# A change to a kernel

A Trainium2 kernel in raw Bass. Each change is traced through the code before it is run; then its result is given, and at the end why.

## The inputs

From the reference program:

~~~python
kernel_name = 'mk_dlrm_tower_d1_rec_r8_64daf3'
~~~

The reference program's inputs, by name, type and shape:

~~~text
r_dense_output: float32 [2048, 128]
ids: int32 [2048, 26]
tbl_0: float32 [12500, 128]
tbl_1: float32 [1250, 128]
tbl_2: float32 [125000, 128]
tbl_3: float32 [1000, 128]
tbl_4: float32 [12500, 128]
tbl_5: float32 [1000, 128]
tbl_6: float32 [1000, 128]
tbl_7: float32 [1000, 128]
tbl_8: float32 [1000, 128]
tbl_9: float32 [1250, 128]
tbl_10: float32 [1250, 128]
tbl_11: float32 [1000, 128]
tbl_12: float32 [12500, 128]
tbl_13: float32 [12500, 128]
tbl_14: float32 [1250, 128]
tbl_15: float32 [1000, 128]
tbl_16: float32 [12500, 128]
tbl_17: float32 [12500, 128]
tbl_18: float32 [1000, 128]
tbl_19: float32 [1250, 128]
tbl_20: float32 [1000, 128]
tbl_21: float32 [12500, 128]
tbl_22: float32 [1250, 128]
tbl_23: float32 [12500, 128]
tbl_24: float32 [1250, 128]
tbl_25: float32 [1250, 128]
W_top1: float32 [607, 512]
b_top1: float32 [512]
W_top2: float32 [512, 256]
b_top2: float32 [256]
W_top3: float32 [256, 1]
~~~

## The kernel

This version passes the check below.

~~~python
from contextlib import ExitStack
import concourse.bass as bass
import numpy as np
from concourse import mybir
P = 128
B, D = 2048, 128
TABLES = 26
SLOTS = TABLES + 1
TILES = B // P
PAIR = 2 * P
STEPS = B // PAIR
ONEHOT_TABLES = [3, 5, 6, 7, 8, 11, 15, 18, 20, 1]
ROWS_OF = {3: 1000, 5: 1000, 6: 1000, 7: 1000, 8: 1000, 11: 1000, 15: 1000, 18: 1000, 20: 1000, 1: 1250}
GATHERED = [t for t in range(TABLES) if t not in ONEHOT_TABLES]
ONE, GATH = len(ONEHOT_TABLES), len(GATHERED)
SLOT_TABLES = GATHERED + ONEHOT_TABLES
CHUNK_ROWS = 125
CHUNKS = [ROWS_OF[t] // CHUNK_ROWS for t in ONEHOT_TABLES]
CHUNK_BASE = [sum(CHUNKS[:u]) for u in range(ONE)]
ALL_CHUNKS = sum(CHUNKS)
HALVES = 2
HALF = [c // HALVES for c in CHUNKS]
ONEHOT_BUFFERS = 4
UNIT_HALVES = HALVES * ONE
GROUP = 4
GROUPS = [range(s, s + GROUP) for s in range(0, GATH, GROUP)]
assert GATH % GROUP == 0
NG = len(GROUPS)
FIRST_ONEHOT = 1 + GATH
SPAN = 32
SHARE = P // SPAN
QUADS = P // SHARE
HALF_QUADS = QUADS // 2
SIDE = SLOTS - 1
PAIRS = SLOTS * (SLOTS - 1) // 2
TWOS = SIDE // 2
FILLED = TWOS * (TWOS + 1)
COLUMNS = 3 * P // 2
LANES = 2 * QUADS
H1, H2 = 512, 256
N1 = H1 // P
TURNS = [list(range(m, min(m + 4, TWOS))) for m in range(0, TWOS, 4)]
NT = len(TURNS)
WORK = 3
PAIR_FILLS = [(0, 1), (2,)]
TURN_BANK = [(n + 1) % WORK for n in range(NT)]
PAIR_BANK = [2, 1]
H1_BANK = [0, 1]
H2_BANK, GRAM_BANK = 0, 2
SPLIT_PRODUCTS = [(0, 0), (1, 0), (0, 1)]
FIRST_STEPS = [(3, 0), (3, 1)] + [(k, n) for k in range(3) for n in (0, 1)]
FIRST_STEPS += [(k, n) for k in range(2) for n in (2, 3)] + [(k, n) for k in (3, 2) for n in (2, 3)]
AHEAD = 2
IN_EMB_T = 7
TURNS_ACT, TURNS_DVE = [n for n in range(NT) if n % 2 == 0], [n for n in range(NT) if n % 2]
def pair_base(m):
    return m * (m + 1)
def build(nc, dense_t, ids, ids_t, tables, w1, w2, b2, w3, y):
    f32, f32r, f16, i32 = mybir.dt.float32, mybir.dt.float32r, mybir.dt.float16, mybir.dt.int32
    ALU = mybir.AluOpType
    ACT = mybir.ActivationFunctionType
    ids_v = ids.rearrange("(p t) f -> p t f", t=TILES)
    ctx = ExitStack()
    with ctx:
        def sb(name, shape, dt=f32):
            return ctx.enter_context(nc.sbuf_tensor(name, shape, dt))
        def sem(name):
            return ctx.enter_context(nc.semaphore(name))
        emb = sb("emb", [P, 2, GATH, D])
        emb_t = sb("emb_t", [P, 2, P, SPAN])
        ids_sb = sb("ids_sb", [P, 2, TABLES], i32)
        dense_sb = sb("dense_sb", [P, PAIR])
        dense_in = sb("dense_in", [P, 2, PAIR], f32r)
        hi = sb("hi", [CHUNK_ROWS, ALL_CHUNKS, D], f32r)
        lo = sb("lo", [CHUNK_ROWS, ALL_CHUNKS, D], f32r)
        onehot = sb("onehot", [CHUNK_ROWS, ONEHOT_BUFFERS, max(HALF), PAIR], f32r)
        ids_b = sb("ids_b", [P, ONE, PAIR], i32)
        row_i = {c: sb(f"row_i{c}", [P, c], i32) for c in sorted(set(CHUNKS))}
        ident = sb("ident", [P, P])
        gram = sb("gram", [P, SIDE, 2, QUADS])
        pairs_home = sb("pairs", [P, max(SHARE * COLUMNS, max(CHUNKS) * D)])
        pairs = pairs_home[:, 0:SHARE * COLUMNS].rearrange("l (j c) -> l j c", j=SHARE)
        top_in = sb("top_in", [P, 4, 2, PAIR], f32r)
        w1_sb = [sb(f"w1_{part}", [P, 4, H1], f32r) for part in ("hi", "lo")]
        w2_sb = [sb(f"w2_{part}", [P, N1, H2], f32r) for part in ("hi", "lo")]
        w1_twice = sb("w1_twice", [P, H1])
        w3_sb = sb("w3_sb", [P, H2])
        b2_sb = sb("b2_sb", [P, H2])
        h2 = sb("h2", [P, 2, H2])
        y_pair = sb("y_pair", [P, 2])
        y_sb = sb("y_sb", [P, TILES])
        pairs_in = [top_in[:, 1:4, a, :] for a in range(2)]
        h1_in = [[top_in[:, k, a, :] for k in (1, 2, 0, 3)] for a in range(2)]
        gram_row = gram[:, :, :, :].rearrange("p g t q -> p (g t q)")
        pairs_row = pairs_home[:, :]
        w1_dense = h2[:, :, :].rearrange("p a n -> p (a n)")
        w1_raw = gram_row[:, 0:3 * H1].rearrange("p (k n) -> p k n", k=3)
        w2_raw = pairs_row[:, 0:N1 * H2].rearrange("p (k n) -> p k n", k=N1)
        whole = CHUNKS[0] * D
        homes = [emb_t[:, :, :, :].rearrange("p t s f -> p (t s f)")[:, k * whole:(k + 1) * whole] for k in range(IN_EMB_T)]
        homes += [emb[:, 1, :, :].rearrange("p s d -> p (s d)")[:, k * whole:(k + 1) * whole] for k in range(2)]
        homes.append(pairs_row)
        raw = [home[0:CHUNK_ROWS, 0:c * D].rearrange("p (c d) -> p c d", c=c) for home, c in zip(homes, CHUNKS)]
        rows_ps = ctx.enter_context(nc.psum_tensor("rows_ps", [P, 2, PAIR], f32))
        oh_ps = [ctx.enter_context(nc.psum_tensor(f"oh_ps{k}", [P, 2, PAIR], f32)) for k in range(2)]
        tr_ps = [ctx.enter_context(nc.psum_tensor(f"tr_ps{k}", [P, GROUP, P], f32)) for k in range(2)]
        row_f = {c: rows_ps[:, k, 0:c] for k, c in enumerate(row_i)}
        work_ps = [ctx.enter_context(nc.psum_tensor(f"work_ps{k}", [P, 4 * P], f32)) for k in range(WORK)]
        ids_ready = [sem(f"ids_ready{i}") for i in range(2)]
        gathered = [[sem(f"gathered{i}_{g}") for g in range(NG)] for i in range(2)]
        table_ready = [sem(f"table_ready{u}") for u in range(ONE)]
        ids_b_ready = [sem(f"ids_b_ready{k}") for k in range(ONE // 2)]
        dense_ready = sem("dense_ready")
        w1_ready = sem("w1_ready")
        w1_dense_ready = sem("w1_dense_ready")
        w2_ready = sem("w2_ready")
        vectors_ready = sem("vectors_ready")
        zeroed = sem("zeroed")
        consts_made = sem("consts_made")
        rows_made = sem("rows_made")
        pads_made = sem("pads_made")
        columns_made = sem("columns_made")
        hi_made = sem("hi_made")
        lo_made = sem("lo_made")
        w1_summed = sem("w1_summed")
        w_hi_made = sem("w_hi_made")
        w_lo_made = sem("w_lo_made")
        onehot_ready = sem("onehot_ready")
        onehot_used = sem("onehot_used")
        onehot_moved = sem("onehot_moved")
        transposed = sem("transposed")
        slots_moved = sem("slots_moved")
        dense_put = sem("dense_put")
        gram_ready = sem("gram_ready")
        gram_moved = sem("gram_moved")
        turned = sem("turned")
        pairs_act = sem("pairs_act")
        pairs_dve = sem("pairs_dve")
        pairs_turned = sem("pairs_turned")
        dense_hi_made = sem("dense_hi_made")
        dense_lo_made = sem("dense_lo_made")
        pairs_hi_made = sem("pairs_hi_made")
        pairs_lo_made = sem("pairs_lo_made")
        h1_ready = sem("h1_ready")
        h1_hi_made = sem("h1_hi_made")
        h1_lo_made = sem("h1_lo_made")
        h2_ready = sem("h2_ready")
        h2_biased = sem("h2_biased")
        h2_folded = sem("h2_folded")
        y_made = sem("y_made")
        y_stored = sem("y_stored")
        gather_begun, turn_begun = sem("gather_begun"), sem("turn_begun")
        LAST = STEPS - 1
        def turned_pairs(f):
            n = len(PAIR_FILLS[f])
            return work_ps[PAIR_BANK[f]][:, 0:n * PAIR].rearrange("k (j a q) -> k a j q", a=n, j=SHARE)
        def h1_parts(f):
            return [top_in[:, 1:3, a, :] if f == 0 else top_in[:, 0:4:3, a, :] for a in range(2)]
        block = ctx.enter_context(nc.Block())
        @block.sync
        def _(sp):
            def load_ids(tile, i):
                sp.dma_start(ids_sb[:, i:i + 1, :], ids_v[:, bass.ds(tile, 1), :]).then_inc(ids_ready[i], 16)
            def load_table(u):
                table = tables[ONEHOT_TABLES[u]].rearrange("(p c) d -> p c d", c=CHUNKS[u])
                for rows in (slice(0, 112), slice(112, CHUNK_ROWS)):
                    sp.dma_start(raw[u][rows, :, :], table[rows, :, :]).then_inc(table_ready[u], 16)
            def spread_ids(b, k):
                sp.dma_start(ids_b[:, 2 * k:2 * k + 2, :], ids_t[bass.ds(b, 1), 2 * k:2 * k + 2, :].to_broadcast([P, 2, PAIR]))\
                  .then_inc(ids_b_ready[k], 16)
            def load_dense(b):
                sp.dma_start(dense_sb[:, :], dense_t[:, bass.ds(b * PAIR, PAIR)]).then_inc(dense_ready, 16)
            load_ids(0, 0)
            for u in range(ONE):
                load_table(u)
                if u == 3:
                    load_ids(1, 1)
                if u % 2 and u + 1 < ONE:
                    spread_ids(0, (u + 1) // 2)
            load_dense(0)
            sp.dma_start(w1_raw, w1[D:D + 3 * P, :].rearrange("(k p) n -> p k n", p=P)).then_inc(w1_ready, 16)
            sp.dma_start(w1_dense, w1[0:D, :]).then_inc(w1_dense_ready, 16)
            sp.dma_start(w1_twice[:, :], w1[D + 3 * P:D + 3 * P + D, :]).then_inc(w1_dense_ready, 16)
            sp.dma_start(b2_sb[:, :], b2.rearrange("(a n) -> a n", a=1).to_broadcast([P, H2])).then_inc(vectors_ready, 16)
            sp.dma_start(w3_sb[:, :], w3.rearrange("(a n) o -> a (n o)", a=1).to_broadcast([P, H2]))\
              .then_inc(vectors_ready, 16)
            sp.wait_ge(lo_made, ONE)
            sp.dma_start(w2_raw, w2.rearrange("(k p) n -> p k n", p=P)).then_inc(w2_ready, 16)
            with sp.Fori(1, STEPS) as b:
                for k in range(2):
                    sp.wait_ge(onehot_ready, b * UNIT_HALVES + ((2 * k + 2) * HALVES - UNIT_HALVES))
                    spread_ids(b, k)
                for g in range(NG):
                    sp.wait_ge(gathered[0][g], b * (16 * GROUP))
                load_ids(b * 2, 0)
                for k in range(2, ONE // 2):
                    sp.wait_ge(onehot_ready, b * UNIT_HALVES + ((2 * k + 2) * HALVES - UNIT_HALVES))
                    spread_ids(b, k)
                for g in range(NG):
                    sp.wait_ge(gathered[1][g], b * (16 * GROUP))
                load_ids(b * 2 + 1, 1)
                sp.wait_ge(dense_put, b)
                sp.wait_ge(dense_lo_made, b)
                load_dense(b)
            sp.wait_ge(y_made, STEPS + 1)
            sp.dma_start(y.rearrange("(p t) o -> p (t o)", t=TILES), y_sb[:, :]).then_inc(y_stored, 16)
            sp.wait_ge(y_stored, 16)
        @block.gpsimd
        def _(pool):
            pool.memset(ident[:, :], 0.0).then_inc(zeroed, 1)
            for c in row_i:
                pool.iota(row_i[c][:, :], pattern=[[1, c]], base=0, channel_multiplier=c).then_inc(consts_made, 1)
            pool.wait_ge(zeroed, 1)
            pool.affine_select(out=ident[:, :], in_=ident[:, :], compare_op=ALU.not_equal, fill=1.0, base=0,
                               pattern=[[-1, P]], channel_multiplier=1).then_inc(consts_made, 1)
            def gather(i, g):
                for s in GROUPS[g]:
                    t = GATHERED[s]
                    pool.indirect_dma_start(
                        emb[:, i, s, :], None, tables[t],
                        bass.IndirectOffsetOnAxis(ap=ids_sb[:, i, t:t + 1], axis=0),
                    ).then_inc(gathered[i][g], 16)
            for i in range(2):
                pool.wait_ge(ids_ready[i], 16)
                for g in range(NG):
                    if i == 1 and g % 2 == 0:
                        pool.wait_ge(lo_made, IN_EMB_T + g // 2 + 1)
                        pool.sem_inc(gather_begun, 1)
                    gather(i, g)
            with pool.Fori(1, STEPS) as b:
                for i in range(2):
                    pool.wait_ge(ids_ready[i], b * 16 + 16)
                    for g in range(NG):
                        if g % 2 == 0:
                            pool.wait_ge(transposed, b * (2 * NG) + (i * NG + g + 2 - 2 * NG))
                            pool.sem_inc(gather_begun, 1)
                        gather(i, g)
        @block.scalar
        def _(act):
            act.dma_start(ids_b[:, 0:2, :], ids_t[0:1, 0:2, :].to_broadcast([P, 2, PAIR])).then_inc(ids_b_ready[0], 16)
            def table_hi(u):
                place = slice(CHUNK_BASE[u], CHUNK_BASE[u] + CHUNKS[u])
                act.wait_ge(table_ready[u], 32)
                act.activation(hi[:, place, :], raw[u], ACT.Copy).then_inc(hi_made, 1)
            def take_onehot(b, u):
                act.wait_ge(onehot_used, b * UNIT_HALVES + HALVES * (u + 1))
                act.activation(emb_t[:, :, :, FIRST_ONEHOT + u],
                               oh_ps[u % 2][:, 0, :].rearrange("d (t p) -> d t p", t=2), ACT.Copy)\
                   .then_inc(onehot_moved, 1)
            def put_dense(b):
                act.wait_ge(dense_ready, b * 16 + 16)
                act.activation(emb_t[:, :, :, 0], dense_sb[:, :].rearrange("d (t p) -> d t p", t=2), ACT.Copy)\
                   .then_inc(dense_put, 1)
            def dense_hi(b):
                act.activation(dense_in[:, 0, :], dense_sb[:, :], ACT.Copy).then_inc(dense_hi_made, 1)
            def take_slots(b, i, g):
                act.wait_ge(transposed, b * (2 * NG) + (i * NG + g + 1))
                act.activation(emb_t[:, i, :, 1 + GROUP * g:1 + GROUP * (g + 1)],
                               tr_ps[g % 2][:, :, :].rearrange("d f p -> d p f"), ACT.Copy).then_inc(slots_moved, 1)
            def take_gram(b, i, u):
                act.wait_ge(gram_ready, b * 4 + (2 * i + u + 1))
                act.activation(gram[:, :, i, u * HALF_QUADS:(u + 1) * HALF_QUADS],
                               work_ps[GRAM_BANK].rearrange("r (q g) -> r g q", g=SPAN)[:, 0:SIDE, :], ACT.Copy)\
                   .then_inc(gram_moved, 1)
            def take_turn(b, n):
                act.wait_ge(turned, b * NT + (n + 1))
                for k, m in enumerate(TURNS[n]):
                    last = act.activation(
                        pairs[:, :, pair_base(m):pair_base(m + 1)],
                        work_ps[TURN_BANK[n]][:, k * P:(k + 1) * P].rearrange("l (j f) -> l j f", j=SHARE)[:, :, 0:2 * m + 2],
                        ACT.Copy)
                last.then_inc(pairs_act, 1)
            def pairs_hi(b, f):
                act.wait_ge(pairs_turned, b * 2 + (f + 1))
                ks = PAIR_FILLS[f]
                act.activation(pairs_in[0][:, ks[0]:ks[-1] + 1, :].rearrange("k a (q j) -> k a q j", j=SHARE),
                               turned_pairs(f).rearrange("k a j q -> k a q j"), ACT.Copy).then_inc(pairs_hi_made, 1)
            def relu_hi(b, f):
                act.wait_ge(h1_ready, b * 2 + (f + 1))
                act.activation(h1_parts(f)[0], work_ps[H1_BANK[f]].rearrange("p (a n) -> p a n", a=2), ACT.Relu)\
                   .then_inc(h1_hi_made, 1)
            for u in range(IN_EMB_T):
                table_hi(u)
            act.wait_ge(lo_made, IN_EMB_T)
            for u in range(ONE):
                if u + IN_EMB_T < ONE:
                    table_hi(u + IN_EMB_T)
                take_onehot(0, u)
                if u == 1:
                    take_slots(0, 0, 0)
                    take_slots(0, 0, 1)
                if u == 2:
                    take_slots(0, 0, 2)
                    take_slots(0, 0, 3)
                if u == 3:
                    act.wait_ge(w1_ready, 16)
                    act.activation(w1_sb[0][:, 0:3, :], w1_raw, ACT.Copy).then_inc(w_hi_made, 1)
                if u == 7:
                    act.wait_ge(pads_made, 1)
                    put_dense(0)
                    dense_hi(0)
                    take_slots(0, 1, 0)
                    take_slots(0, 1, 1)
                if u == 8:
                    take_slots(0, 1, 2)
                    take_slots(0, 1, 3)
            act.wait_ge(w_lo_made, 1)
            for i in range(2):
                for u in range(2):
                    take_gram(0, i, u)
            act.wait_ge(w1_summed, 1)
            act.activation(w1_sb[0][:, 3, :], w1_dense, ACT.Copy).then_inc(w_hi_made, 1)
            act.wait_ge(w2_ready, 16)
            act.activation(w2_sb[0][:, :, :], w2_raw, ACT.Copy).then_inc(w_hi_made, 1)
            act.wait_ge(columns_made, 2)
            with act.Fori(1, STEPS) as b:
                take_onehot(b, 0)
                take_onehot(b, 1)
                put_dense(b)
                take_slots(b, 0, 0)
                take_slots(b, 0, 1)
                take_turn(b - 1, 0)
                take_onehot(b, 2)
                take_slots(b, 0, 2)
                take_slots(b, 0, 3)
                take_onehot(b, 3)
                take_turn(b - 1, 2)
                take_onehot(b, 4)
                take_onehot(b, 5)
                for f in range(2):
                    pairs_hi(b - 1, f)
                take_onehot(b, 6)
                take_onehot(b, 7)
                take_slots(b, 1, 0)
                take_slots(b, 1, 1)
                take_onehot(b, 8)
                take_slots(b, 1, 2)
                take_slots(b, 1, 3)
                take_onehot(b, 9)
                take_gram(b, 0, 0)
                relu_hi(b - 1, 0)
                take_gram(b, 0, 1)
                relu_hi(b - 1, 1)
                dense_hi(b)
                take_gram(b, 1, 0)
                take_gram(b, 1, 1)
            for n in TURNS_ACT:
                take_turn(LAST, n)
            for f in range(2):
                pairs_hi(LAST, f)
            for f in range(2):
                relu_hi(LAST, f)
        @block.vector
        def _(dve):
            dve.wait_ge(consts_made, len(row_i) + 1)
            for c in row_i:
                last = dve.tensor_copy(row_f[c], row_i[c][:, :])
            last.then_inc(rows_made, 1)
            dve.wait_ge(rows_made, 1)
            def make_onehot(b, u, s):
                n = HALVES * u + s
                h = HALF[u]
                if s == 0 and u % 2 == 0:
                    dve.wait_ge(ids_b_ready[u // 2], b * 16 + 16)
                if not (isinstance(b, int) and b * UNIT_HALVES + n < ONEHOT_BUFFERS):
                    dve.wait_ge(onehot_used, b * UNIT_HALVES + (n + 1 - ONEHOT_BUFFERS))
                dve.tensor_tensor(
                    onehot[:, n % ONEHOT_BUFFERS, 0:h, :],
                    ids_b[0:CHUNK_ROWS, u, :].unsqueeze(1).to_broadcast([CHUNK_ROWS, h, PAIR]),
                    row_f[CHUNKS[u]][0:CHUNK_ROWS, s * h:(s + 1) * h].unsqueeze(2).to_broadcast([CHUNK_ROWS, h, PAIR]),
                    ALU.is_equal).then_inc(onehot_ready, 1)
            def make_table(b, u):
                for s in range(HALVES):
                    make_onehot(b, u, s)
            def table_lo(u):
                place = slice(CHUNK_BASE[u], CHUNK_BASE[u] + CHUNKS[u])
                dve.wait_ge(hi_made, u + 1)
                dve.tensor_tensor(lo[:, place, :], raw[u], hi[:, place, :].bitcast(f32), ALU.subtract)\
                   .then_inc(lo_made, 1)
            def dense_lo(b):
                dve.wait_ge(dense_hi_made, b + 1)
                dve.tensor_tensor(dense_in[:, 1, :], dense_sb[:, :], dense_in[:, 0, :].bitcast(f32),
                                  ALU.subtract).then_inc(dense_lo_made, 1)
            def take_turn(b, n):
                dve.wait_ge(turned, b * NT + (n + 1))
                for k, m in enumerate(TURNS[n]):
                    last = dve.tensor_copy(
                        pairs[:, :, pair_base(m):pair_base(m + 1)],
                        work_ps[TURN_BANK[n]][:, k * P:(k + 1) * P].rearrange("l (j f) -> l j f", j=SHARE)[:, :, 0:2 * m + 2])
                last.then_inc(pairs_dve, 1)
            def pairs_lo(b, f):
                dve.wait_ge(pairs_hi_made, b * 2 + (f + 1))
                ks = PAIR_FILLS[f]
                hi_part, lo_part = (pairs_in[a][:, ks[0]:ks[-1] + 1, :].rearrange("k a (q j) -> k a q j", j=SHARE)
                                    for a in range(2))
                dve.tensor_tensor(lo_part, turned_pairs(f).rearrange("k a j q -> k a q j"), hi_part.bitcast(f32),
                                  ALU.subtract).then_inc(pairs_lo_made, 1)
            def relu_lo(b, f):
                dve.wait_ge(h1_hi_made, b * 2 + (f + 1))
                hi_part, lo_part = h1_parts(f)
                dve.scalar_tensor_tensor(lo_part, work_ps[H1_BANK[f]].rearrange("p (a n) -> p a n", a=2), 0.0,
                                         hi_part.bitcast(f32), ALU.max, ALU.subtract).then_inc(h1_lo_made, 1)
            def last_layer(b):
                dve.wait_ge(h2_ready, b + 1)
                dve.wait_ge(y_made, b + 1)
                dve.tensor_tensor(h2[:, :, :], work_ps[H2_BANK].rearrange("p (t n) -> p t n", t=2),
                                  b2_sb[:, :].unsqueeze(1).to_broadcast([P, 2, H2]), ALU.add).then_inc(h2_biased, 1)
                dve.wait_ge(h2_biased, b + 2)
                for t in range(2):
                    dve.scalar_tensor_tensor(h2[:, t, :], h2[:, t, :], 0.0, w3_sb[:, :], ALU.max, ALU.mult,
                                             accum_out=y_pair[:, t:t + 1]).then_inc(h2_folded, 1)
                dve.wait_ge(h2_folded, b * 2 + 2)
                dve.tensor_copy(y_sb[:, bass.ds(b * 2, 2)], y_pair[:, :]).then_inc(y_made, 1)
            def first_onehot(u):
                dve.wait_ge(lo_made, u + 1)
                make_table(0, u)
            for u in range(IN_EMB_T):
                table_lo(u)
                if u < 2:
                    first_onehot(u)
            for u in range(2, ONE):
                first_onehot(u)
                if u - 2 + IN_EMB_T < ONE:
                    table_lo(u - 2 + IN_EMB_T)
                if u == 6:
                    dve.wait_ge(w_hi_made, 1)
                    dve.tensor_tensor(w1_sb[1][:, 0:3, :], w1_raw, w1_sb[0][:, 0:3, :].bitcast(f32),
                                      ALU.subtract).then_inc(w_lo_made, 1)
                if u == 7:
                    dve.memset(emb_t[:, :, :, SLOTS:SPAN], 0.0).then_inc(pads_made, 1)
            make_table(1, 0)
            dve.wait_ge(w1_dense_ready, 2 * 16)
            dve.tensor_tensor(w1_dense, w1_dense, w1_twice[:, :], ALU.add).then_inc(w1_summed, 1)
            make_table(1, 1)
            dense_lo(0)
            dve.wait_ge(w_hi_made, 2)
            dve.wait_ge(w1_summed, 1)
            dve.tensor_tensor(w1_sb[1][:, 3, :], w1_dense, w1_sb[0][:, 3, :].bitcast(f32), ALU.subtract)\
               .then_inc(w_lo_made, 1)
            dve.wait_ge(w_hi_made, 3)
            dve.tensor_tensor(w2_sb[1][:, :, :], w2_raw, w2_sb[0][:, :, :].bitcast(f32), ALU.subtract)\
               .then_inc(w_lo_made, 1)
            dve.wait_ge(w_lo_made, 3)
            dve.memset(pairs[:, :, FILLED:FILLED + 1], 1.0).then_inc(columns_made, 1)
            dve.memset(pairs[:, :, FILLED + 1:COLUMNS], 0.0).then_inc(columns_made, 1)
            dve.wait_ge(columns_made, 2)
            dve.wait_ge(vectors_ready, 2 * 16)
            dve.sem_inc(y_made, 1)
            make_table(1, 2)
            make_table(1, 3)
            with dve.Fori(1, STEPS) as b:
                take_turn(b - 1, 1)
                make_table(b, 4)
                take_turn(b - 1, 3)
                make_table(b, 5)
                make_table(b, 6)
                make_table(b, 7)
                for f in range(2):
                    pairs_lo(b - 1, f)
                make_table(b, 8)
                make_table(b, 9)
                with dve.If(b < LAST):
                    make_table(b + 1, 0)
                    make_table(b + 1, 1)
                for f in range(2):
                    relu_lo(b - 1, f)
                dense_lo(b)
                with dve.If(b < LAST):
                    make_table(b + 1, 2)
                    make_table(b + 1, 3)
                last_layer(b - 1)
            for n in TURNS_DVE:
                take_turn(LAST, n)
            for f in range(2):
                pairs_lo(LAST, f)
            for f in range(2):
                relu_lo(LAST, f)
            last_layer(LAST)
        @block.tensor
        def _(pe):
            pe.wait_ge(consts_made, len(row_i) + 1)
            pe.sem_inc(onehot_moved, AHEAD)
            pe.sem_inc(slots_moved, AHEAD)
            pe.sem_inc(pairs_lo_made, AHEAD)
            pe.sem_inc(h1_lo_made, AHEAD)
            pe.sem_inc(pairs_act, AHEAD)
            pe.sem_inc(h2_biased, 1)
            def unit(b, u):
                pe.wait_ge(onehot_moved, b * ONE + (u - 1 + AHEAD))
                for s in range(HALVES):
                    pe.wait_ge(onehot_ready, b * UNIT_HALVES + (HALVES * u + s + 1))
                    for c in range(HALF[u]):
                        chunk = s * HALF[u] + c
                        for part in (hi, lo):
                            mm = pe.matmul(oh_ps[u % 2][:, 0, :], part[:, CHUNK_BASE[u] + chunk, :],
                                           onehot[:, (HALVES * u + s) % ONEHOT_BUFFERS, c, :],
                                           start=chunk == 0 and part is hi, stop=chunk == CHUNKS[u] - 1 and part is lo)
                    mm.then_inc(onehot_used, 1)
            def transposes(b, i, g):
                pe.wait_ge(gathered[i][g], b * (16 * GROUP) + 16 * GROUP)
                n = i * NG + g
                pe.wait_ge(slots_moved, b * (2 * NG) + (n - 1 + AHEAD))
                for k, s in enumerate(GROUPS[g]):
                    t = pe.transpose(tr_ps[g % 2][:, k, :], emb[:, i, s, :], ident[:, :])
                t.then_inc(transposed, 1)
            def gram_products(b, i, u, part):
                if part == 0 and (i, u) == (0, 0):
                    pe.wait_ge(onehot_moved, b * ONE + (ONE + AHEAD))
                    pe.wait_ge(dense_put, b + 1)
                    pe.wait_ge(slots_moved, b * (2 * NG) + (2 * NG + AHEAD))
                    pe.wait_ge(pairs_lo_made, b * 2 + (AHEAD - 1))
                elif part == 0:
                    pe.wait_ge(gram_moved, b * 4 + (2 * i + u))
                for q in range(part * HALF_QUADS // 2, (part + 1) * HALF_QUADS // 2):
                    for j in range(SHARE):
                        sample = (u * HALF_QUADS + q) * SHARE + j
                        mm = pe.matmul(work_ps[GRAM_BANK][j * SPAN:(j + 1) * SPAN, q * SPAN:q * SPAN + SIDE],
                                       emb_t[:, i, sample, :], emb_t[:, i, sample, 1:SLOTS], start=True, stop=True)
                if part == 1:
                    mm.then_inc(gram_ready, 1)
            def turn(b, n):
                if n == 0:
                    pe.wait_ge(gram_moved, b * 4 + 4)
                if n == 2:
                    pe.wait_ge(h2_biased, b + 1)
                if n >= WORK:
                    pe.wait_ge(pairs_act, b * len(TURNS_ACT) + (TURNS_ACT.index(n - WORK) + 1 + AHEAD))
                if n != 1:
                    pe.sem_inc(turn_begun, 1)
                for k, m in enumerate(TURNS[n]):
                    t = pe.transpose(work_ps[TURN_BANK[n]][:, k * P:(k + 1) * P],
                                     gram[:, 2 * m:2 * m + 2, :, :].rearrange("f a t q -> f (a t q)"), ident[:, :])
                t.then_inc(turned, 1)
            def turn_pairs(b):
                pe.wait_ge(pairs_act, b * len(TURNS_ACT) + (len(TURNS_ACT) + AHEAD))
                pe.wait_ge(pairs_dve, b * len(TURNS_DVE) + len(TURNS_DVE))
                pe.sem_inc(turn_begun, 1)
                for j in range(SHARE):
                    t = pe.transpose(work_ps[PAIR_BANK[0]][:, j * P:(j + 1) * P], pairs[:, j, 0:P], ident[:, :])
                t.then_inc(pairs_turned, 1)
                for j in range(SHARE):
                    col = slice(j * LANES, (j + 1) * LANES)
                    pe.transpose(work_ps[PAIR_BANK[1]][0:LANES, col], pairs[0:LANES, j, P:COLUMNS], ident[0:LANES, 0:LANES])
                for j in range(SHARE):
                    col = slice(j * LANES, (j + 1) * LANES)
                    t = pe.matmul(work_ps[PAIR_BANK[1]][LANES:P, col], pairs[:, j, P:COLUMNS], ident[:, LANES:P],
                                  start=True, stop=True)
                t.then_inc(pairs_turned, 1)
            def h1_out(n):
                return work_ps[H1_BANK[n // 2]][:, (n % 2) * PAIR:(n % 2 + 1) * PAIR]
            def first(b, steps):
                for step in steps:
                    k, n = FIRST_STEPS[step]
                    for w, x in SPLIT_PRODUCTS:
                        mm = pe.matmul(h1_out(n), w1_sb[w][:, k, n * P:(n + 1) * P],
                                       dense_in[:, x, :] if k == 3 else pairs_in[x][:, k, :],
                                       start=step in (0, 8) and (w, x) == (0, 0),
                                       stop=step in (7, 15) and (w, x) == SPLIT_PRODUCTS[-1])
                    if step in (11, 15):
                        mm.then_inc(h1_ready, 1)
            def first_begun(b):
                pe.wait_ge(dense_lo_made, b + 1)
                pe.wait_ge(pairs_lo_made, b * 2 + (2 + AHEAD))
            def second(b, t):
                for k in range(N1):
                    if t == 0 and k % 2 == 0:
                        pe.wait_ge(h1_lo_made, b * 2 + (k // 2 + 1 + AHEAD))
                    for w, x in SPLIT_PRODUCTS:
                        mm = pe.matmul(work_ps[H2_BANK][:, t * H2:(t + 1) * H2], h1_in[x][k][:, t * P:(t + 1) * P],
                                       w2_sb[w][:, k, :], start=k == 0 and (w, x) == (0, 0),
                                       stop=k == N1 - 1 and (w, x) == SPLIT_PRODUCTS[-1])
                if t == 1:
                    mm.then_inc(h2_ready, 1)
            unit(0, 0)
            unit(0, 1)
            with pe.Fori(0, STEPS) as b:
                transposes(b, 0, 0)
                transposes(b, 0, 1)
                with pe.If(b > 0):
                    turn(b - 1, 0)
                    turn(b - 1, 1)
                unit(b, 2)
                transposes(b, 0, 2)
                transposes(b, 0, 3)
                unit(b, 3)
                with pe.If(b > 0):
                    turn(b - 1, 2)
                    turn(b - 1, 3)
                unit(b, 4)
                unit(b, 5)
                with pe.If(b > 0):
                    turn_pairs(b - 1)
                unit(b, 6)
                unit(b, 7)
                transposes(b, 1, 0)
                transposes(b, 1, 1)
                unit(b, 8)
                transposes(b, 1, 2)
                transposes(b, 1, 3)
                unit(b, 9)
                with pe.If(b > 0):
                    first_begun(b - 1)
                    first(b - 1, range(0, 4))
                gram_products(b, 0, 0, 0)
                with pe.If(b > 0):
                    first(b - 1, range(4, 8))
                gram_products(b, 0, 0, 1)
                with pe.If(b > 0):
                    first(b - 1, range(8, 12))
                gram_products(b, 0, 1, 0)
                with pe.If(b > 0):
                    first(b - 1, range(12, 16))
                gram_products(b, 0, 1, 1)
                with pe.If(b < LAST):
                    unit(b + 1, 0)
                gram_products(b, 1, 0, 0)
                with pe.If(b < LAST):
                    unit(b + 1, 1)
                gram_products(b, 1, 0, 1)
                with pe.If(b > 0):
                    second(b - 1, 0)
                gram_products(b, 1, 1, 0)
                with pe.If(b > 0):
                    second(b - 1, 1)
                gram_products(b, 1, 1, 1)
            for n in range(NT):
                turn(LAST, n)
            turn_pairs(LAST)
            first_begun(LAST)
            first(LAST, range(len(FIRST_STEPS)))
            for t in range(2):
                second(LAST, t)
def kernel(**inputs):
    import concourse.bacc as bacc
    from concourse.bass_utils import run_bass_kernel_spmd
    nc = bacc.Bacc("TRN2", target_bir_lowering=False, num_devices=1, dynamic_dma_scratch_size=8192)
    arrays = {}
    def give(name, a):
        a = np.ascontiguousarray(a)
        arrays[name] = a
        return nc.dram_tensor(name, a.shape, mybir.dt.from_np(a.dtype), kind="ExternalInput").ap()
    ids = np.asarray(inputs["ids"])
    w1 = np.asarray(inputs["W_top1"])
    slot_feature = [0] + [1 + t for t in SLOT_TABLES]
    blank = np.zeros((1, H1), w1.dtype)
    bias = np.asarray(inputs["b_top1"])[None]
    def weights(a, c):
        if c >= FILLED:
            return bias if c == FILLED and a == 0 else blank
        m = next(m for m in range(TWOS) if c < pair_base(m + 1))
        f, g = c - pair_base(m), 2 * m + 1 + a
        if f >= g:
            return blank
        i, j = sorted((slot_feature[f], slot_feature[g]))
        row = D + i * SLOTS - i * (i + 1) // 2 + j - i - 1
        return w1[row:row + 1]
    places = [(0, c) for c in range(P)] + [(1, c) for c in range(P)]
    places += [(a, c) for a in range(2) for c in range(P, COLUMNS)]
    w1 = np.concatenate([w1[:D]] + [weights(a, c) for a, c in places] + [w1[D + PAIRS:]])
    ids_t = ids[:, ONEHOT_TABLES].reshape(P, STEPS, 2, ONE).transpose(1, 3, 2, 0).reshape(STEPS, ONE, PAIR)
    dense_t = np.asarray(inputs["r_dense_output"]).reshape(P, TILES, D).transpose(2, 1, 0).reshape(D, B)
    args = [give("dense_t", dense_t), give("ids", ids), give("ids_t", ids_t)]
    args.append([give(f"table{t}", inputs[f"tbl_{t}"]) for t in range(TABLES)])
    args += [give("w1", w1), give("w2", inputs["W_top2"]),
             give("b2", inputs["b_top2"]), give("w3", inputs["W_top3"])]
    y = nc.dram_tensor("y", (B, 1), mybir.dt.float32, kind="ExternalOutput").ap()
    build(nc, *args, y)
    r = run_bass_kernel_spmd(nc, [arrays], core_ids=[0])
    return r.results[0]["y"]
~~~

## The check

Each version is built for the chip and then run in the instruction-level simulator with its race detector on. The run must end, and the outputs must be finite and agree with the reference within bounds. A version can fail by a data race, a semaphore race, a deadlock, NaN or inf, wrong values, a read of memory that it has not written, or a refusal by the build. The simulator fills memory that was never written with NaN and refuses most reads of bytes that still belong to an earlier tile.

## Change 1, to the kernel above

~~~diff
--- before.py
+++ after.py
@@ -51,7 +51,8 @@
 FIRST_STEPS = [(3, 0), (3, 1)] + [(k, n) for k in range(3) for n in (0, 1)]
 FIRST_STEPS += [(k, n) for k in range(2) for n in (2, 3)] + [(k, n) for k in (3, 2) for n in (2, 3)]
 AHEAD = 2
-IN_EMB_T = 7
+IN_EMB, IN_EMB_T = 2, 3
+OWN_HOMES = IN_EMB + IN_EMB_T
 TURNS_ACT, TURNS_DVE = [n for n in range(NT) if n % 2 == 0], [n for n in range(NT) if n % 2]
 def pair_base(m):
     return m * (m + 1)
@@ -97,9 +98,9 @@
         w1_raw = gram_row[:, 0:3 * H1].rearrange("p (k n) -> p k n", k=3)
         w2_raw = pairs_row[:, 0:N1 * H2].rearrange("p (k n) -> p k n", k=N1)
         whole = CHUNKS[0] * D
-        homes = [emb_t[:, :, :, :].rearrange("p t s f -> p (t s f)")[:, k * whole:(k + 1) * whole] for k in range(IN_EMB_T)]
-        homes += [emb[:, 1, :, :].rearrange("p s d -> p (s d)")[:, k * whole:(k + 1) * whole] for k in range(2)]
-        homes.append(pairs_row)
+        homes = [emb[:, 1, :, :].rearrange("p s d -> p (s d)")[:, k * whole:(k + 1) * whole] for k in range(IN_EMB)]
+        homes += [emb_t[:, :, :, :].rearrange("p t s f -> p (t s f)")[:, k * whole:(k + 1) * whole] for k in range(IN_EMB_T)]
+        homes += [(gram_row, pairs_row)[k % 2] for k in range(ONE - OWN_HOMES)]
         raw = [home[0:CHUNK_ROWS, 0:c * D].rearrange("p (c d) -> p c d", c=c) for home, c in zip(homes, CHUNKS)]
         rows_ps = ctx.enter_context(nc.psum_tensor("rows_ps", [P, 2, PAIR], f32))
         oh_ps = [ctx.enter_context(nc.psum_tensor(f"oh_ps{k}", [P, 2, PAIR], f32)) for k in range(2)]
@@ -172,19 +173,22 @@
                 sp.dma_start(dense_sb[:, :], dense_t[:, bass.ds(b * PAIR, PAIR)]).then_inc(dense_ready, 16)
             load_ids(0, 0)
             for u in range(ONE):
+                if u >= OWN_HOMES + 2:
+                    sp.wait_ge(lo_made, u - 1)
                 load_table(u)
-                if u == 3:
+                if u == 2:
                     load_ids(1, 1)
                 if u % 2 and u + 1 < ONE:
                     spread_ids(0, (u + 1) // 2)
-            load_dense(0)
-            sp.dma_start(w1_raw, w1[D:D + 3 * P, :].rearrange("(k p) n -> p k n", p=P)).then_inc(w1_ready, 16)
-            sp.dma_start(w1_dense, w1[0:D, :]).then_inc(w1_dense_ready, 16)
-            sp.dma_start(w1_twice[:, :], w1[D + 3 * P:D + 3 * P + D, :]).then_inc(w1_dense_ready, 16)
+                if u + 1 == OWN_HOMES + 2:
+                    load_dense(0)
+                    sp.dma_start(w1_dense, w1[0:D, :]).then_inc(w1_dense_ready, 16)
+                    sp.dma_start(w1_twice[:, :], w1[D + 3 * P:D + 3 * P + D, :]).then_inc(w1_dense_ready, 16)
             sp.dma_start(b2_sb[:, :], b2.rearrange("(a n) -> a n", a=1).to_broadcast([P, H2])).then_inc(vectors_ready, 16)
             sp.dma_start(w3_sb[:, :], w3.rearrange("(a n) o -> a (n o)", a=1).to_broadcast([P, H2]))\
               .then_inc(vectors_ready, 16)
             sp.wait_ge(lo_made, ONE)
+            sp.dma_start(w1_raw, w1[D:D + 3 * P, :].rearrange("(k p) n -> p k n", p=P)).then_inc(w1_ready, 16)
             sp.dma_start(w2_raw, w2.rearrange("(k p) n -> p k n", p=P)).then_inc(w2_ready, 16)
             with sp.Fori(1, STEPS) as b:
                 for k in range(2):
@@ -222,10 +226,10 @@
                     ).then_inc(gathered[i][g], 16)
             for i in range(2):
                 pool.wait_ge(ids_ready[i], 16)
+                if i == 1:
+                    pool.wait_ge(lo_made, IN_EMB)
+                    pool.sem_inc(gather_begun, 1)
                 for g in range(NG):
-                    if i == 1 and g % 2 == 0:
-                        pool.wait_ge(lo_made, IN_EMB_T + g // 2 + 1)
-                        pool.sem_inc(gather_begun, 1)
                     gather(i, g)
             with pool.Fori(1, STEPS) as b:
                 for i in range(2):
@@ -279,39 +283,41 @@
                 act.wait_ge(h1_ready, b * 2 + (f + 1))
                 act.activation(h1_parts(f)[0], work_ps[H1_BANK[f]].rearrange("p (a n) -> p a n", a=2), ACT.Relu)\
                    .then_inc(h1_hi_made, 1)
-            for u in range(IN_EMB_T):
+            for u in range(OWN_HOMES):
                 table_hi(u)
-            act.wait_ge(lo_made, IN_EMB_T)
+            act.wait_ge(lo_made, OWN_HOMES)
             for u in range(ONE):
-                if u + IN_EMB_T < ONE:
-                    table_hi(u + IN_EMB_T)
                 take_onehot(0, u)
+                if 1 <= u and u - 1 + OWN_HOMES < ONE:
+                    table_hi(u - 1 + OWN_HOMES)
                 if u == 1:
                     take_slots(0, 0, 0)
                     take_slots(0, 0, 1)
                 if u == 2:
                     take_slots(0, 0, 2)
                     take_slots(0, 0, 3)
-                if u == 3:
-                    act.wait_ge(w1_ready, 16)
-                    act.activation(w1_sb[0][:, 0:3, :], w1_raw, ACT.Copy).then_inc(w_hi_made, 1)
-                if u == 7:
+                if u == 5:
                     act.wait_ge(pads_made, 1)
                     put_dense(0)
                     dense_hi(0)
+                if u == 6:
+                    act.wait_ge(w1_summed, 1)
+                    act.activation(w1_sb[0][:, 3, :], w1_dense, ACT.Copy).then_inc(w_hi_made, 1)
+                if u == 7:
                     take_slots(0, 1, 0)
                     take_slots(0, 1, 1)
                 if u == 8:
+                    act.wait_ge(w1_ready, 16)
+                    act.activation(w1_sb[0][:, 0:3, :], w1_raw, ACT.Copy).then_inc(w_hi_made, 1)
                     take_slots(0, 1, 2)
                     take_slots(0, 1, 3)
-            act.wait_ge(w_lo_made, 1)
-            for i in range(2):
-                for u in range(2):
-                    take_gram(0, i, u)
-            act.wait_ge(w1_summed, 1)
-            act.activation(w1_sb[0][:, 3, :], w1_dense, ACT.Copy).then_inc(w_hi_made, 1)
+            act.wait_ge(w_lo_made, 2)
+            take_gram(0, 0, 0)
             act.wait_ge(w2_ready, 16)
             act.activation(w2_sb[0][:, :, :], w2_raw, ACT.Copy).then_inc(w_hi_made, 1)
+            take_gram(0, 0, 1)
+            take_gram(0, 1, 0)
+            take_gram(0, 1, 1)
             act.wait_ge(columns_made, 2)
             with act.Fori(1, STEPS) as b:
                 take_onehot(b, 0)
@@ -414,29 +420,29 @@
             def first_onehot(u):
                 dve.wait_ge(lo_made, u + 1)
                 make_table(0, u)
-            for u in range(IN_EMB_T):
+            for u in range(OWN_HOMES):
                 table_lo(u)
                 if u < 2:
                     first_onehot(u)
+            dve.memset(emb_t[:, :, :, SLOTS:SPAN], 0.0).then_inc(pads_made, 1)
             for u in range(2, ONE):
                 first_onehot(u)
-                if u - 2 + IN_EMB_T < ONE:
-                    table_lo(u - 2 + IN_EMB_T)
-                if u == 6:
+                if 3 <= u and u - 3 + OWN_HOMES < ONE:
+                    table_lo(u - 3 + OWN_HOMES)
+                if u == 5:
+                    dve.wait_ge(w1_dense_ready, 2 * 16)
+                    dve.tensor_tensor(w1_dense, w1_dense, w1_twice[:, :], ALU.add).then_inc(w1_summed, 1)
+                if u == 8:
+                    dense_lo(0)
                     dve.wait_ge(w_hi_made, 1)
-                    dve.tensor_tensor(w1_sb[1][:, 0:3, :], w1_raw, w1_sb[0][:, 0:3, :].bitcast(f32),
-                                      ALU.subtract).then_inc(w_lo_made, 1)
-                if u == 7:
-                    dve.memset(emb_t[:, :, :, SLOTS:SPAN], 0.0).then_inc(pads_made, 1)
+                    dve.wait_ge(w1_summed, 1)
+                    dve.tensor_tensor(w1_sb[1][:, 3, :], w1_dense, w1_sb[0][:, 3, :].bitcast(f32), ALU.subtract)\
+                       .then_inc(w_lo_made, 1)
+            dve.wait_ge(w_hi_made, 2)
+            dve.tensor_tensor(w1_sb[1][:, 0:3, :], w1_raw, w1_sb[0][:, 0:3, :].bitcast(f32), ALU.subtract)\
+               .then_inc(w_lo_made, 1)
             make_table(1, 0)
-            dve.wait_ge(w1_dense_ready, 2 * 16)
-            dve.tensor_tensor(w1_dense, w1_dense, w1_twice[:, :], ALU.add).then_inc(w1_summed, 1)
             make_table(1, 1)
-            dense_lo(0)
-            dve.wait_ge(w_hi_made, 2)
-            dve.wait_ge(w1_summed, 1)
-            dve.tensor_tensor(w1_sb[1][:, 3, :], w1_dense, w1_sb[0][:, 3, :].bitcast(f32), ALU.subtract)\
-               .then_inc(w_lo_made, 1)
             dve.wait_ge(w_hi_made, 3)
             dve.tensor_tensor(w2_sb[1][:, :, :], w2_raw, w2_sb[0][:, :, :].bitcast(f32), ALU.subtract)\
                .then_inc(w_lo_made, 1)
~~~

### Trace

1. Hunks in order.
   - Constants: `IN_EMB, IN_EMB_T = 2, 3`, `OWN_HOMES = 5`.
   - `homes`: tables 0-1 go to `emb[:, 1]`, 2-4 to `emb_t`, and 5-9 alternate `gram_row`, `pairs_row`, `gram_row`, `pairs_row`, `gram_row`.
   - SP: `lo_made` waits before loads 7-9; ids, dense and w1_dense loads move; `w1_raw` is loaded after `lo_made >= 10`.
   - Pool: one wait, `lo_made >= 2`, before the gathers of i=1.
   - ACT: table_hi staggered by one take; w1_dense hi at u==6, w1_raw hi at u==8, w2 hi after the first `take_gram`; wait `w_lo_made, 2`.
   - DVE: pad memset before u=2; `table_lo(u - 3 + 5)`; w1 sum at u==5; dense_lo and the dense part's lo at u==8; w1_raw lo after the loop.

2. Do the homes fit? `whole` = 8*128 = 1024 words. `emb[:, 1]` has 16*128 = 2048, exactly two. `emb_t` has 8192 and 3072 are used. `gram_row` has 26*2*32 = 1664; table 9 needs 10*128 = 1280 and w1_raw 1536. `pairs_row` has max(768, 1280) = 1280; w2_raw takes 1024. There are 2+3+5 = 10 homes. All slices are in bounds.

3. Is a shared home overwritten early? Load 7 (gram, held by table 5) waits `lo_made >= 6`; load 8 (pairs, table 6) waits 7; load 9 (gram, table 7) waits 8. Each lo waited `hi_made, u + 1`, so the ACT reads are covered too. `w1_raw` into gram and `w2_raw` into pairs come after `sp.wait_ge(lo_made, ONE)`, when tables 8 and 9 are finished. Ordered.

4. Do the gathers hit raw data? `emb[:, 1]` holds tables 0 and 1 only, and `pool.wait_ge(lo_made, IN_EMB)` is 2. The removed per-group waits guarded tables 7-8 in the old homes, so nothing remains uncovered. `ids_sb` i=1 is read after `ids_ready[1]`. No instruction waits on `gather_begun`, so its lower count is harmless.

5. `emb_t` holds tables 2-4. ACT's first write there, `take_onehot(0, 0)`, follows `act.wait_ge(lo_made, OWN_HOMES)` = 5. The DVE memset of slots 27-31 follows `table_lo(4)` on the same queue. ACT's reads of tables 2-4 are ordered by the `hi_made` waits. But is DVE's own read by `table_lo(4)` ordered before the write? The last `lo_made` wait was 2, so no semaphore separates them; formerly `first_onehot(7)` waited 8. This is write-after-read on one engine. The Trainium skill calls VectorE's queue strict FIFO and says the next op normally starts only when the pipe has emptied. Its measured hazard is a later op reading stale output, and here the later op reads nothing. The earlier op's input elements enter the pipe ahead of the memset's output. It does not state a write-after-read guarantee outright, so a small risk stays.
   The pad bytes are disjoint from slots 17-26 and 1-16 that ACT writes meanwhile. `put_dense(0)` follows `pads_made >= 1`, and PE waits `dense_put`, so the pads are visible to the gram products.

6. Does the prologue deadlock? ACT makes hi 0-4; DVE makes lo 0-4 and one-hots 0-3; PE runs units 0 and 1, giving used=4.
   - DVE u=2: n=4,5 need used 1,2. u=3: n=6,7 need 3,4; then lo(5) needs hi 6, which ACT gives at u=1 after used>=4.
   - PE unit 2 needs `onehot_moved` 3, that is 2 seeded plus take 0; used=6. DVE u=4: n=8,9 need 5,6; lo(6) needs hi 7, made by ACT at u=2 after used>=6.
   - Load 7 needs lo 6, present. ACT u=3 makes hi(7); DVE u=5 makes lo(7), so lo_made=8 releases load 9. Load 8 was released at 7.
   - ACT u=4 and u=5 make hi(8), hi(9) with used 10 and 12, whose one-hots DVE made at u=4 and 5. DVE u=6 and 7 make lo(8), lo(9), ahead of `first_onehot(8)` and `(9)`, which wait 9 and 10.
   - ids: `spread_ids(0, 3)` is issued at SP u=5, `(0, 4)` at u=7, before DVE u=6 and u=8 need them.

   No cycle up to here.

7. The middle trips. DVE u=5 waits `w1_dense_ready` 32; both loads are issued at SP u=6, which has no wait. ACT u=5 waits pads (done) and dense. ACT u=6 waits `w1_summed`, raised at DVE u=5. DVE u=8 waits `dense_hi_made` 1 (ACT u=5) and `w_hi_made` 1 (ACT u=6, after take 6 with used 14, from one-hots of DVE u=6). DVE u=9 needs used 15,16 from unit 7, which needs takes 0-5. ACT u=8 waits `w1_ready`, issued after lo 10 at DVE u=7. PE's `transposes(0, 1, 2)` needs `slots_moved` 7, five real moves; `take_slots(0, 1, 0)` at ACT u=7 gives it. All progress.

8. Weight phases: `w_hi_made` 1 is now the dense part, 2 is w1_raw, 3 is w2. DVE waits 1 for `[:, 3, :]`, 2 for `[:, 0:3, :]`, 3 for w2, so the counts match. The in-place sum is followed by `dve.wait_ge(w1_summed, 1)` before its reader. `w_lo_made` 2 means w1_raw has been read, so `take_gram`, which overwrites gram, is covered by ACT's wait for 2. `w_lo_made, 3` still precedes the writes to pairs and to h2.

9. Loop entry. ACT does take_gram(0,0,0), then waits w2. PE's gram (0,1) part 0 needs `gram_moved` 1, already given. Part 1 then unit(1,0) needs DVE's make_table(1,0), which needs used>=17 and `ids_b` of b=1. SP issues that once `onehot_ready >= 4`, after the w2 DMA, without waiting on the latter. DVE makes tables (1,0),(1,1) with used up to 20, then waits w_hi 3, which needs no further PE work. ACT's remaining three gram moves match gram_ready 2, 3, 4. make_table(1,2) needs used 21,22 from unit(1,0), and (1,3) needs 23,24 from unit(1,1). The latter sits after gram (1,0) part 0, which waits `gram_moved` 2, given by ACT after w2. It closes. The steady loops and the last trip are unchanged.

10. Semaphores: each moved counter (`w_hi_made`, `w_lo_made`, `lo_made`) keeps one incrementing engine. `w1_dense_ready` has two DMAs and is awaited only at the full 32. `dense_ready` has one DMA in flight per step: the next waits `dense_put` and `dense_lo_made`. No PSUM tensor changes its home, and every new operand is an SBUF one of the earlier dtype and shape class.

11. Weighing: slots, counts and cycles close. The riskiest new access is the early pad memset over table 4's raw bytes, closed for ACT by `dve.wait_ge(hi_made, u + 1)` and for DVE by queue order alone. If anything fails, a data race reported there is first. The expectation is a pass.

Verdict before the run: it passes the check (chance of passing: 81 in 100).

### Result

The version failed with a data race.

~~~text
RaceCondition: Single-core race (core 0)
WRITE(emb_t) without proper synchronization with prior op READ(emb_t) which is DVE instruction #9, but this WRITE is only synchronized with DVE instructions through #6.
Prior Instruction I-660 : DVE TensorTensor wait:S[hi_made]>=3 out=[dt.float32r@lo_set+2048:[[10496, 125], [1, 1024]]] in=[dt.float32@emb_t_set:[[8192, 125], [1, 1024]], dt.float32@hi_set+2048:[[10496, 125], [1, 1024]]] op=AluOpType.subtract  update:S[lo_made]++1
Current Instruction I-665 : DVE Memset out=[dt.float32@emb_t_set+27:[[8192, 128], [32, 256], [1, 5]]] mode=Const constant=0  update:S[pads_made]++1
~~~

## Trying a fix

Step 5 found this race and dismissed it: DVE #9, waiting `hi_made` >= 3, is `table_lo(2)`, #6 is `table_lo(1)`, and `lo_made` was last awaited at 2. The moved pad memset I-665 must await `lo_made` 5, since tables 3 and 4 share the fault.

~~~diff
--- before.py
+++ after.py
@@ -425,4 +425,5 @@
                 if u < 2:
                     first_onehot(u)
+            dve.wait_ge(lo_made, OWN_HOMES)
             dve.memset(emb_t[:, :, :, SLOTS:SPAN], 0.0).then_inc(pads_made, 1)
             for u in range(2, ONE):
~~~

`dve.wait_ge(lo_made, OWN_HOMES)` orders the memset after the reads of `table_lo(2)`, `(3)` and `(4)`. Those five increments depend on loads 0 to 4, `table_hi` and the other waits ahead of them on DVE (`consts_made`, `rows_made`, `ids_b_ready[0]`), none of which waits for the pads, so no cycle arises, and no count or space changes. The shared homes in `gram_row` and `pairs_row` and the in-place sum already have counted waits. The remaining risk is a second fault in the reordered weight phases that the early stop hid. Chance of passing: 88 in 100.

The patched version passed the check.

The pass confirms that waiting for `lo_made` at 5 removes the race and that the moved loads and weight phases, with this wait, run to the end with correct outputs; the patched version was not run on a chip. It cures the fault with exactly the count needed. A memset right after `first_onehot(4)`, which already waits for 5, would likely need no new wait; no run tested that.

## Why change 1 failed

The rule comes from the message: for the race detector, sharing the DVE queue does not order a later write after an earlier read, so a wait or an explicit drain must cover that read. In the kernel before the change, the memset at `u == 7` followed `first_onehot(7)`, whose wait for 8 covered all seven tables then in `emb_t`.

Harm on a chip is not settled. The Trainium skill calls the Vector queue strict FIFO and measures stale data for a same-engine read-after-write, a different case. Harm is likely absent for the reported pair, which has two further subtractions between.

The trace in hindsight. Step 5 reached the place and had the right number: "the last `lo_made` wait was 2, so no semaphore separates them". It then let the hazard go because the later op reads nothing, and step 11 closed it "by queue order alone". That assumed that the race detector accepts queue order for a write after a read. The printed code pointed the other way: `dve.wait_ge(w_lo_made, 3)` stands before the memsets of `pairs`, which overwrite bytes that DVE had read as `w2_raw`.

Step 5 also looked only at `table_lo(4)`, while the exposure begins at `table_lo(2)`. The deciding waits of steps 3 and 6 to 9 hold.

To carry over. When a write moves earlier over bytes that its own engine has read, recount the completion waits and explicit drains in front of it, waits that reach the read through another engine included, and require that they cover every such read; under this race detector, order on the DVE queue does not replace them.
